# A change to a kernel

A Trainium2 kernel in Tile for eight cores. Each change is traced through the code before it is run; then its result is given, and at the end why.

## The inputs

From the reference program:

~~~python
kernel_name = 'mk_decoder_postln_d1_seqx_r8_d3d1ed'
~~~

The reference program's inputs, by name, type and shape, before any split over the cores:

~~~text
x: bfloat16 [64, 64, 256]
ctx_2048: bfloat16 [64, 64, 256]
L0_attn_qkv_w: bfloat16 [768, 256]
L0_attn_qkv_b: bfloat16 [768]
L0_attn_out_w: bfloat16 [256, 256]
L0_attn_out_b: bfloat16 [256]
L0_attn_alibi_slopes: bfloat16 [16]
L0_xattn_Wh: bfloat16 [2, 128, 128]
L0_xattn_wg_w: bfloat16 [256, 256]
L0_xattn_wo_w: bfloat16 [256, 256]
L0_xattn_gn_gamma: bfloat16 [256]
L0_xattn_gn_beta: bfloat16 [256]
L0_ffn_gate_w: bfloat16 [64, 256]
L0_ffn_experts_w1: bfloat16 [64, 176, 256]
L0_ffn_experts_w2: bfloat16 [64, 256, 176]
L0_ffn_shared_gate_up: bfloat16 [704, 256]
L0_ffn_shared_down: bfloat16 [256, 352]
~~~

## The kernel

This version passes the check below. Parts that the changes do not touch are left out, as marked.

~~~python
import contextlib
import math
import ml_dtypes
import numpy as np
import concourse.bass as bass
import concourse.tile as tile
from concourse import mybir
from concourse.libnrt import ArmIdentity, get_dma_mask_from_physical
AXES = ("core_a", "core_b", "hbm")
BF = mybir.dt.bfloat16
F32 = mybir.dt.float32
ALU = mybir.AluOpType
ACT = mybir.ActivationFunctionType
AX = mybir.AxisListType
NEG = -1.0e9
def input_shard_spec():
    return {
        "x": (AXES, None, None),
        "ctx_2048": (AXES, None, None),
        "L0_ffn_experts_w1": (AXES, None, None),
        "L0_ffn_experts_w2": (AXES, None, None),
    }
def _tables():
# ... lines 24 to 33 left out
    on = np.zeros((128, 2, 32))
# ... lines 35 to 55 left out
    par = (p // 16) % 2
# ... lines 57 to 60 left out
    D = np.where(expo[None] <= 0, gam[:, None, None] ** expo[None], 0.0)
    D = D / np.sqrt(D.sum(-1))[:, None, :] / math.sqrt(128.0)
# ... lines 63 to 70 left out
        res.append((np.concatenate(parts, axis=1).astype(dt), offs))
    return res
def kernel(tc, ins, outs):
    nc = tc.nc
    out = outs[0]
    GROUPS = [list(range(8))]
    tabs = _tables()
    dram = [nc.inline_tensor(tb, name="tbl%d" % i) for i, (tb, _) in enumerate(tabs)]
    with contextlib.ExitStack() as outer:
# ... lines 80 to 82 left out
        ep = early.enter_context(tc.sbuf_pool(name="early", bufs=1))
        pp = early.enter_context(tc.psum_pool(name="ps", bufs=6))
        pwp = early.enter_context(tc.psum_pool(name="pw", bufs=1))
        def ps(dt=F32):
            return pp.tile([128, 512 if dt == F32 else 1024], dt, name="ps", tag="ps")
        def pw(dt=F32):
            return pwp.tile([128, 2, 512 if dt == F32 else 1024], dt, name="pw", tag="pw")
        nc.scalar.preload_act_table_set("natural_log_exp_and_others")
        wall = cp.tile([128, 8, 5888], BF, name="wall")
        sall = cp.tile([128, 8, 64], F32, name="sall")
        x_sb = ep.tile([128, 4, 256], BF, name="x_sb", tag="g7")
        nc.sync.dma_start(out=x_sb[:], in_=ins["x"][:, :, :].rearrange("b (s t) d -> (b s) t d", t=4))
        Ts = [(cp if i in (0, 2) else ep).tile([128, tb.shape[1]], BF if i < 3 else F32, name="T%d" % i) for i, (tb, _) in enumerate(tabs)]
        TO = {n: (i, a, b) for i, (_, o) in enumerate(tabs) for n, (a, b) in o.items()}
        def tb_(n):
            i, a, b = TO[n]
            return Ts[i][:, a:b]
        nc.scalar.dma_start(out=Ts[0][:], in_=dram[0][:, :])
        wqkv = ep.tile([128, 6, 256], BF, name="wqkv", tag="g12")
        nc.sync.dma_start(out=wqkv[:], in_=ins["L0_attn_qkv_w"][:, :].rearrange("(c p) h -> p c h", p=128))
        slop = ep.tile([128, 16], BF, name="slop")
        nc.scalar.dma_start(out=slop[:], in_=ins["L0_attn_alibi_slopes"][:].rearrange("(o n) -> o n", o=1).broadcast_to([128, 16]))
        rows = ep.tile([6, 128], BF, name="rows")
        nc.scalar.dma_start(out=rows[:], in_=ins["L0_attn_qkv_b"][:].rearrange("(m p) -> m p", p=128))
        nc.sync.dma_start(out=Ts[3][:], in_=dram[3][:, :])
        orow = ep.tile([1, 256], BF, name="orow")
        nc.sync.dma_start(out=orow[:], in_=ins["L0_attn_out_b"][:].rearrange("(o n) -> o n", o=1))
        w1a = ep.tile([128, 8, 256], BF, name="w1a", tag="g4")
        w1b = ep.tile([96, 4, 256], BF, name="w1b")
# ... lines 112 to 115 left out
        w2n = ep.tile([128, 2, 8, 176], BF, name="w2n", tag="g6")
# ... lines 117 to 119 left out
        outw = ep.tile([128, 2, 256], BF, name="outw")
        nc.sync.dma_start(out=outw[:], in_=ins["L0_attn_out_w"][:, :].rearrange("(c p) h -> p c h", p=128))
        ctx_sb = ep.tile([128, 4, 256], BF, name="ctx_sb")
        nc.sync.dma_start(out=ctx_sb[:], in_=ins["ctx_2048"][:, :, :].rearrange("(t b) s d -> (b s) t d", b=2))
        wh = ep.tile([128, 2, 128], BF, name="wh")
        nc.sync.dma_start(out=wh[:], in_=ins["L0_xattn_Wh"][:, :, :].rearrange("h d e -> d h e"))
        wg = ep.tile([128, 2, 256], BF, name="wg")
        nc.sync.dma_start(out=wg[:], in_=ins["L0_xattn_wg_w"][:, :].rearrange("(c p) h -> p c h", p=128))
        wo = ep.tile([128, 2, 256], BF, name="wo")
        nc.sync.dma_start(out=wo[:], in_=ins["L0_xattn_wo_w"][:, :].rearrange("(c p) h -> p c h", p=128))
        gnb = ep.tile([128, 2, 256], BF, name="gnb")
        nc.sync.dma_start(out=gnb[:, 0, :], in_=ins["L0_xattn_gn_gamma"][:].rearrange("(o n) -> o n", o=1).broadcast_to([128, 256]))
        nc.sync.dma_start(out=gnb[:, 1, :], in_=ins["L0_xattn_gn_beta"][:].rearrange("(o n) -> o n", o=1).broadcast_to([128, 256]))
        gate = ep.tile([64, 256], BF, name="gate")
        nc.sync.dma_start(out=gate[:], in_=ins["L0_ffn_gate_w"][:, :])
        sgu = ep.tile([128, 2, 3, 256], BF, name="sgu")
# ... lines 136 to 139 left out
        sdn = ep.tile([128, 2, 352], BF, name="sdn")
        nc.sync.dma_start(out=sdn[:], in_=ins["L0_ffn_shared_down"][:, :].rearrange("(c p) i -> p c i", p=128))
        nc.sync.dma_start(out=Ts[2][:], in_=dram[2][:, :])
        ident = tb_("ident")
        ones = cp.tile([1, 128], BF, name="ones")
        nc.vector.memset(ones[:], 1.0)
        onec = cp.tile([128, 1], BF, name="onec")
        nc.vector.memset(onec[:], 1.0)
        vP = ep.tile([128, 4, 8, 64], BF, name="vP", tag="g5")
        nc.gpsimd.memset(vP[:], 0.0)
        eps = cp.tile([128, 2], F32, name="eps")
        nc.gpsimd.memset(eps[:, 0:1], 1e-5)
        nc.gpsimd.memset(eps[:, 1:2], 1e-3)
        ev = [0]
        def evac(out_ap, in_ap, eng=None):
            ev[0] += 1
            e = eng or ("v" if ev[0] % 2 else "s")
            if e == "v":
                nc.vector.tensor_copy(out_ap, in_ap)
            else:
                nc.scalar.copy(out_ap, in_ap)
        def trans(dst, s):
            np_ = s.shape[0]
            nc.tensor.transpose(dst, s, ident[0:np_, 0:np_])
        order = contextlib.ExitStack()
        order.enter_context(tc.manual_schedule(engines={mybir.EngineType.PE}))
        warm = ep.tile([128, 512], BF, name="warm", tag="g2")
        nc.gpsimd.memset(warm[:], 0.0)
        wt = pw()
        for _ in range(7):
            nc.tensor.matmul(wt[:, 0], lhsT=warm[:, 0:128], rhs=warm[:], start=True, stop=True)
        xT = ep.tile([128, 2, 512], BF, name="xT", tag="g8")
        for c in range(2):
            t = ps(BF)
            for tt in range(4):
                trans(t[:, tt * 128:(tt + 1) * 128], x_sb[:, tt, c * 128:(c + 1) * 128])
            evac(xT[:, c].rearrange("p (n t) -> p t n", t=4), t[:, 0:512].rearrange("p (t n) -> p t n", t=4), "vs"[c])
        wqT = ep.tile([128, 2, 6, 128], BF, name="wqT", tag="g14")
        for mp in range(3):
            t = ps(BF)
            tv = t[:, 0:512].rearrange("p (c m n) -> p c m n", c=2, m=2)
            for m2 in range(2):
                for c in range(2):
                    trans(tv[:, c, m2], wqkv[:, mp * 2 + m2, c * 128:(c + 1) * 128])
            evac(wqT[:, :, mp * 2:mp * 2 + 2, :], tv, "vsv"[mp])
        t = ps(BF)
        trans(t[:, 0:6], rows[0:6, :])
        bcol = ep.tile([128, 6], F32, name="bcol")
        nc.vector.tensor_copy(bcol[:], t[:, 0:6])
        bvc = ep.tile([128, 2], BF, name="bvc")
        nc.vector.tensor_copy(bvc[:], t[:, 4:6])
        qbs = ep.tile([128, 2, 2], F32, name="qbs")
        nc.vector.tensor_tensor(qbs[:], bcol[:, 0:2].unsqueeze(2).to_broadcast([128, 2, 2]),
                                tb_("par").unsqueeze(1).to_broadcast([128, 2, 2]), ALU.mult)
        qE = ep.tile([128, 2, 8, 2, 64], BF, name="qE", tag="g3")
        kT = ep.tile([128, 2, 512], BF, name="kT", tag="g11")
        par = tb_("par")
        for which in range(2):
            for c in range(2):
                m = which * 2 + c
                t = ps()
                for hc in range(2):
                    nc.tensor.matmul(t[:], lhsT=wqT[:, hc, m, :], rhs=xT[:, hc, :], start=hc == 0, stop=hc == 1)
                tv = t[:].rearrange("p (b q) -> p b q", b=8)
                if which == 0:
                    nc.vector.tensor_scalar(qE[:, c, :, 0, :], tv, bcol[:, c:c + 1], par[:, 0:1], ALU.add, ALU.mult)
                    nc.scalar.activation(qE[:, c, :, 1, :], tv, ACT.Identity, bias=qbs[:, c, 1:2], scale=par[:, 1:2])
                elif c == 0:
                    nc.vector.tensor_scalar(kT[:, c, :], t[:], bcol[:, 2:3], None, ALU.add)
                else:
                    nc.scalar.activation(kT[:, c, :], t[:], ACT.Identity, bias=bcol[:, 3:4])
        wmine = cp.tile([128, 4, 1472], BF, name="wmine", tag="g0")
        nc.gpsimd.memset(wmine[:, :, 1216:1472], 0.0)
        def weights1(g, e_):
            m2 = slice(2 * g, 2 * g + 2)
            t = pw(BF)
            for hc in range(2):
                for a in range(4):
                    trans(t[:, hc, a * 128:(a + 1) * 128], w1a[:, 4 * g + a, hc * 128:(hc + 1) * 128])
                for m in range(2):
                    trans(t[:, hc, 512 + m * 96:608 + m * 96], w1b[:, 2 * g + m, hc * 128:(hc + 1) * 128])
            for hc in range(2):
                evac(wmine[:, m2, hc * 352:hc * 352 + 256], t[:, hc, 0:512].rearrange("p (m n) -> p m n", m=2), e_[hc])
                evac(wmine[:, m2, hc * 352 + 256:hc * 352 + 352], t[:, hc, 512:704].rearrange("p (m n) -> p m n", m=2), e_[hc])
        def weights2(g, e_):
            m2 = slice(2 * g, 2 * g + 2)
            t = pw(BF)
            for a in range(4):
                for c in range(2):
                    trans(t[:, 0, (a * 2 + c) * 128:(a * 2 + c + 1) * 128], w2n[:, c, 4 * g + a, 0:128])
            for m in range(2):
                for c in range(2):
                    for e2 in range(2):
                        nc.tensor.transpose(t[64 * e2:64 * e2 + 48, 1, m * 256 + c * 128:m * 256 + (c + 1) * 128], w2n[:, c, 4 * g + 2 * m + e2, 128:176],
                                            ident, tile_position=(0, 64 * e2))
            evac(wmine[:, m2, 704:1216], t[:, 0].rearrange("p (m n) -> p m n", m=2), e_[0])
            for e2 in range(2):
                P = slice(64 * e2, 64 * e2 + 48)
                evac(wmine[P, m2, 1216:1472], t[P, 1, 0:512].rearrange("p (m n) -> p m n", m=2), e_[1])
        biasS = ep.tile([128, 4, 2, 64], BF, name="biasS")
        biasT = ep.tile([128, 4, 2, 2, 64], BF, name="biasT")
        tmpS = ep.tile([128, 4, 2, 64], F32, name="tmpS", tag="g13")
        tmpT = ep.tile([128, 4, 2, 2, 64], F32, name="tmpT", tag="g1")
        slv = slop[:].rearrange("p (c j r) -> p j c r", c=2, j=4)
        with tc.high_priority():
            for pr in range(2):
                P = slice(64 * pr, 64 * pr + 64)
                nc.vector.tensor_tensor(tmpS[P], slv[P, :, :, pr].unsqueeze(3).to_broadcast([64, 4, 2, 64]),
                                        tb_("relS")[P].unsqueeze(1).unsqueeze(1).to_broadcast([64, 4, 2, 64]), ALU.mult)
            nc.vector.tensor_tensor(biasS[:], tmpS[:], tb_("negS").unsqueeze(1).unsqueeze(1).to_broadcast([128, 4, 2, 64]), ALU.add)
# ... lines 250 to 254 left out
        mneg = ep.tile([128, 4, 2, 8], BF, name="mneg")
        def scores(bh):
            tv = []
            for jj in range(4):
                tv.append(ps()[:].rearrange("p (c b k) -> p c b k", c=2, b=4))
                nc.tensor.matmul(tv[jj], lhsT=ident, rhs=biasS[:, jj, :, :].unsqueeze(2).to_broadcast([128, 2, 4, 64]), start=True, stop=False, skip_group_check=True)
            for c in range(2):
                for b4 in range(4):
                    b = bh * 4 + b4
                    for jj in range(4):
                        rp = slice(32 * jj, 32 * jj + 32)
                        nc.tensor.matmul(tv[jj][:, c, b4, :], lhsT=qE[rp, c, b].rearrange("p r q -> p (r q)"), rhs=kT[rp, c, b * 64:(b + 1) * 64],
                                         start=False, stop=True, skip_group_check=True, tile_position=(32 * jj, 0))
            for jj in range(4):
                nc.vector.tensor_reduce(mneg[:, jj, :, bh * 4:(bh + 1) * 4], tv[jj], axis=AX.X, op=ALU.max, negate=True)
        PT = ep.tile([128, 4, 2, 2, 2, 2, 64], BF, name="PT", tag="g2")
        selm = tb_("selm").rearrange("p (j f n) -> p j f n", j=4, f=2)
        def scores_t(hf):
            tt_ = []
            for jj in range(4):
                tt_.append(ps())
                nc.tensor.matmul(tt_[jj][:].rearrange("p (c b n) -> p c b n", c=2, b=2), lhsT=ident,
                                 rhs=biasT[:, jj, :, :, :].rearrange("p c r q -> p c (r q)").unsqueeze(2).to_broadcast([128, 2, 2, 128]),
                                 start=True, stop=False, skip_group_check=True)
            for c in range(2):
                for b2 in range(2):
                    for bp in range(2):
                        b = hf * 4 + b2 * 2 + bp
                        for jj in range(4):
                            rp = slice(32 * jj, 32 * jj + 32)
                            o = tt_[jj][64 * bp:64 * bp + 64, (c * 2 + b2) * 128:(c * 2 + b2 + 1) * 128]
                            nc.tensor.matmul(o, lhsT=kT[rp, c, b * 64:(b + 1) * 64], rhs=qE[rp, c, b].rearrange("p r q -> p (r q)"),
                                             start=False, stop=False, skip_group_check=True, tile_position=(32 * jj, 64 * bp))
            return tt_
        def soft(hf, tt_):
            for jj in range(4):
                nc.tensor.matmul(tt_[jj][:], lhsT=selm[0:64, jj, hf, :], rhs=Rm[:].rearrange("p f n -> p (f n)"), start=False, stop=True, skip_group_check=True)
                nc.scalar.activation(PT[:, jj, hf].rearrange("p c b r q -> p (c b r q)"), tt_[jj][:], ACT.Exp)
        weights1(0, "ss")
        scores(0)
        weights2(0, "ss")
        scores(1)
        y = cp.tile([128, 4, 256], BF, name="y")
        cctx = tc.collective(replica_groups=GROUPS, shared_outs=[wall[:], sall[:]], sems=3)
        cc = cctx.__enter__()
        cc.remote_dma_broadcast_einops(wall[:, :, 0:2944], wmine[:, 0:2, :].rearrange("p m n -> p (m n)"), remote_sem=cc.sems[0], repeat="R p f -> S p R f")
        cc.wait_inc(cc.sems[0], 16, acquire=[wall[:, :, 0:2944]])
        wqv = wqT[:].rearrange("p c m n -> p c (m n)")
        t = pw()
        for tt in range(4):
            for hc in range(2):
                nc.tensor.matmul(t[:, tt // 2, (tt % 2) * 256:(tt % 2 + 1) * 256], lhsT=xT[:, hc, tt * 128:(tt + 1) * 128], rhs=wqv[:, hc, 512:768],
                                 start=tt % 2 == 0 and hc == 0, stop=hc == 1, skip_group_check=True)
        tv = t[:].rearrange("p a (b j r d) -> p a b j r d", b=2, r=2, d=16)
        vv = vP[:].rearrange("p (a b) j (r e d) -> p a b j r e d", a=2, r=2, e=2)
        for r_ in range(2):
            for a_ in range(2):
                nc.scalar.copy(vv[:, a_, :, :, r_, r_, :], tv[:, a_, :, :, r_, :])
        owT = ep.tile([128, 2, 256], BF, name="owT")
        t = ps(BF)
        for c in range(2):
            for m in range(2):
                trans(t[:, (c * 2 + m) * 128:(c * 2 + m + 1) * 128], outw[:, m, c * 128:(c + 1) * 128])
        evac(owT[:].rearrange("p c n -> p (c n)"), t[:, 0:512], "v")
        t = ps()
        for c in range(2):
            nc.tensor.matmul(t[0:1, 0:256], lhsT=bvc[:, c:c + 1], rhs=owT[:, c, :], start=c == 0, stop=False, skip_group_check=True)
        nc.tensor.matmul(t[0:1, 0:256], lhsT=ones[:, 0:1], rhs=orow[:], start=False, stop=True, skip_group_check=True)
        brow = ep.tile([1, 256], BF, name="brow")
        nc.vector.tensor_copy(brow[:], t[0:1, 0:256])
        st0 = scores_t(0)
        mt = ps(BF)
        nc.tensor.transpose(mt[0:64, 0:128], mneg[:].rearrange("p j c b -> p (j c b)"), ident)
        Rm = ep.tile([64, 4, 128], BF, name="Rm")
        nc.vector.tensor_tensor(Rm[:], mt[0:64, 0:128].unsqueeze(1).to_broadcast([64, 4, 128]),
                                tb_("maskR")[0:64].unsqueeze(2).to_broadcast([64, 4, 128]), ALU.mult)
        soft(0, st0)
        st1 = scores_t(1)
        soft(1, st1)
        cT = ep.tile([128, 2, 512], BF, name="cT", tag="g12")
        t = pw(BF)
        for c in range(2):
            for tt in range(4):
                trans(t[:, c, tt * 128:(tt + 1) * 128], ctx_sb[:, tt, c * 128:(c + 1) * 128])
        for h in range(2):
            trans(t[:, h, 512:640], wh[:, h, :])
        evac(cT[:], t[:, :, 0:512], "v")
        whT = ep.tile([128, 2, 128], BF, name="whT")
        evac(whT[:], t[:, :, 512:640], "v")
        oT = ep.tile([128, 2, 8, 64], BF, name="oT", tag="g10")
        onesP = tb_("onesP").rearrange("p (r n) -> p r n", r=2)
        def pv_half(hf):
            db = [ps(), ps()]
            ob = [ps(), ps()]
            for par_ in range(2):
                for jj in range(4):
                    for bp in range(2):
                        P = slice(64 * bp, 64 * bp + 64)
                        nc.tensor.matmul(db[bp][32 * jj:32 * jj + 32, 0:256].rearrange("p (f q) -> p f q", f=4),
                                         lhsT=onesP[P, par_, :],
                                         rhs=PT[P, jj, hf, :, :, par_, :].rearrange("p c b q -> p (c b) q"),
                                         start=par_ == 0, stop=False, skip_group_check=True, tile_position=(64 * bp, 32 * jj))
            for c in range(2):
                for b2 in range(2):
                    for par_ in range(2):
                        for jj in range(4):
                            for bp in range(2):
                                P = slice(64 * bp, 64 * bp + 64)
                                nc.tensor.matmul(ob[bp][32 * jj:32 * jj + 32, (c * 2 + b2) * 64:(c * 2 + b2 + 1) * 64],
                                                 lhsT=vP[P, hf * 2 + b2, c * 4 + jj, par_ * 32:par_ * 32 + 32],
                                                 rhs=PT[P, jj, hf, c, b2, par_, :],
                                                 start=c == 0 and b2 == 0 and par_ == 0, stop=False, skip_group_check=True, tile_position=(64 * bp, 32 * jj))
            for bp in range(2):
                rc = wp.tile([128, 256], F32, name="rc")
                nc.scalar.activation(rc[:], db[bp][:, 0:256], ACT.Ln)
                nc.scalar.activation(rc[:], rc[:], ACT.Exp, scale=-1.0)
                nc.vector.tensor_tensor(oT[:, :, bass.ds(hf * 4 + bp, 2, 2), :], ob[bp][:, 0:256].rearrange("p (c b q) -> p c b q", c=2, b=2),
                                        rc[:].rearrange("p (c b q) -> p c b q", c=2, b=2), ALU.mult)
        pv_half(0)
        K1 = ep.tile([128, 2, 512], BF, name="K1", tag="g14")
        t = pw()
        for h in range(2):
            nc.tensor.matmul(t[:, h], lhsT=wh[:, h, :], rhs=cT[:, h], start=True, stop=True)
        evac(K1[:], t[:], "v")
        zb = [ps(), ps()]
        zs = []
        for t in range(4):
            o = zb[t // 2][:, (t % 2) * 256:(t % 2 + 1) * 256]
            nc.tensor.matmul(o, lhsT=ident, rhs=x_sb[:, t, :], start=t % 2 == 0, stop=False, skip_group_check=True)
            nc.tensor.matmul(o, lhsT=ones[:], rhs=brow[:], start=False, stop=False, skip_group_check=True)
            zs.append(o)
        pv_half(1)
        K2 = ep.tile([128, 2, 512], BF, name="K2", tag="g3")
        t = pw()
        for h in range(2):
            nc.tensor.matmul(t[:, h], lhsT=whT[:, h, :], rhs=K1[:, h], start=True, stop=True)
        evac(K2[:], t[:], "v")
        V = ep.tile([128, 2, 512], BF, name="V", tag="g13")
        t = pw()
        for b in range(8):
            for h in range(2):
                nc.tensor.matmul(t[64 * h:64 * h + 64, b // 4, (b % 4) * 128:(b % 4 + 1) * 128], lhsT=cT[:, h, b * 64:(b + 1) * 64], rhs=wh[:, h, :],
                                 start=b % 4 == 0, stop=True, skip_group_check=True, tile_position=(0, 64 * h))
        evac(V[:], t[:], "v")
        oTf = oT[:].rearrange("p c b q -> p c (b q)")
        def stats(pieces, e, nm):
            res = []
            for g in range(0, 4, 2):
                mv = wp.tile([128, 2, 2], F32, name="mv" + nm)
                for i in range(2):
                    n = len(pieces[g + i])
                    st = wp.tile([128, n, 6], F32, name="st%d" % n)
                    for k_, p_ in enumerate(pieces[g + i]):
                        nc.vector.bn_stats(st[:, k_, :], p_)
                    nc.vector.bn_aggr(mv[:, i, :], st[:].rearrange("p n s -> p (n s)"))
                r = wp.tile([128, 2], F32, name="rstd" + nm)
                nc.scalar.activation(r[:], mv[:, :, 1], ACT.Ln, bias=eps[:, e:e + 1])
                nc.scalar.activation(r[:], r[:], ACT.Exp, scale=-0.5)
                res.append((mv, r))
            return res
        def negmr(mv, r, nm):
            m = wp.tile([128, 2], F32, name="nmr" + nm)
            nc.vector.scalar_tensor_tensor(m[:], mv[:, :, 0], -1.0, r[:], ALU.mult, ALU.mult)
            return m
        def layernorm(zs, o16, nm):
            for g, (mv, r) in enumerate(stats([[z] for z in zs], 0, nm)):
                m = negmr(mv, r, nm)
                nc.vector.tensor_scalar(o16[:, 2 * g, :], zs[2 * g], mv[:, 0, 0:1], r[:, 0:1], ALU.subtract, ALU.mult)
                nc.scalar.activation(o16[:, 2 * g + 1, :], zs[2 * g + 1], ACT.Identity, bias=m[:, 1:2], scale=r[:, 1:2])
        for t in range(4):
            for c in range(2):
                nc.tensor.matmul(zs[t], lhsT=oTf[:, c, t::4], rhs=owT[:, c], start=False, stop=c == 1, skip_group_check=True)
        x1b = ep.tile([128, 4, 256], BF, name="x1b")
        layernorm(zs, x1b, "1")
        x1T = ep.tile([128, 2, 4, 2, 64], BF, name="x1T", tag="g9")
        for c in range(2):
            t = ps(BF)
            for tt in range(4):
                trans(t[:, tt * 128:(tt + 1) * 128], x1b[:, tt, c * 128:(c + 1) * 128])
            tv = t[:, 0:512].rearrange("p (t h b s) -> p t h b s", t=4, h=2, b=4)
            for bh in range(2):
                evac(x1T[:, c, :, bh, :].rearrange("p b (s t) -> p t b s", t=4), tv[:, :, bh], "vs"[bh])
        smine = ep.tile([128, 64], F32, name="smine")
        sp = ps()
        for b in range(8):
            for h in range(2):
                nc.tensor.matmul(sp[64 * h:64 * h + 64, 0:64], lhsT=K2[:, h, b * 64:(b + 1) * 64], rhs=x1T[:, h, b % 4, b // 4, :],
                                 start=b == 0, stop=b == 7, skip_group_check=True, tile_position=(0, 64 * h))
        nc.vector.tensor_tensor(smine[:], sp[:, 0:64], tb_("dnT"), ALU.mult)
        cc.remote_dma_broadcast_einops(sall[:], smine[:], remote_sem=cc.sems[2], repeat="R p f -> S p R f")
        cc.wait_inc(cc.sems[2], 16, acquire=[sall[:]], block_collective=True)
        weights1(1, "sv")
        Wga = ep.tile([128, 4, 256], BF, name="Wga", tag="g12")
        Wgm = ep.tile([128, 4, 256], BF, name="Wgm", tag="g3")
        Wbt = ep.tile([128, 4, 256], BF, name="Wbt", tag="g4")
        for half in range(2):
            t = ps()
            for t2 in range(2):
                tt = half * 2 + t2
                for c in range(2):
                    nc.tensor.matmul(t[:, t2 * 256:(t2 + 1) * 256], lhsT=x1T[:, c, tt].rearrange("p h s -> p (h s)"), rhs=wg[:, c, :], start=t2 == 0 and c == 0, stop=c == 1, skip_group_check=True)
            nc.scalar.activation(Wga[:, half * 2:half * 2 + 2].rearrange("p t n -> p (t n)"), t[:], ACT.Relu)
        nc.vector.tensor_tensor(Wgm[:], Wga[:], gnb[:, 0, :].unsqueeze(1).to_broadcast([128, 4, 256]), ALU.mult)
        nc.vector.tensor_tensor(Wbt[:], Wga[:], gnb[:, 1, :].unsqueeze(1).to_broadcast([128, 4, 256]), ALU.mult)
        weights2(1, "sv")
        WbT = ep.tile([128, 2, 2, 4, 64], BF, name="WbT")
        for c in range(2):
            t = ps(BF)
            for tt in range(4):
                trans(t[:, tt * 128:(tt + 1) * 128], Wbt[:, tt, c * 128:(c + 1) * 128])
            evac(WbT[:, c].rearrange("p h b s -> p b h s"), t[:, 0:512].rearrange("p (b h s) -> p b h s", b=4, h=2), "vs"[c])
        WbTf = WbT[:].rearrange("p c h b s -> p c (h b s)")
        cc.remote_dma_broadcast_einops(wall[:, :, 2944:5888], wmine[:, 2:4, :].rearrange("p m n -> p (m n)"), remote_sem=cc.sems[1], repeat="R p f -> S p R f")
        cc.wait_inc(cc.sems[1], 16, acquire=[wall[:, :, 2944:5888]])
        cctx.__exit__(None, None, None)
        zb = [ps(), ps()]
        zs = []
        for t in range(4):
            o = zb[t // 2][:, (t % 2) * 256:(t % 2 + 1) * 256]
            nc.tensor.matmul(o, lhsT=ident, rhs=x1b[:, t, :], start=t % 2 == 0, stop=False, skip_group_check=True)
            for c in range(2):
                nc.tensor.matmul(o, lhsT=WbTf[:, c, t::4], rhs=wo[:, c, :], start=False, stop=False, skip_group_check=True)
            zs.append(o)
        gT = cp.tile([128, 2, 64], BF, name="gT")
        sguT = cp.tile([128, 2, 2, 352], BF, name="sguT")
        t = pw(BF)
        for hc in range(2):
            tv = t[:, hc, 0:704].rearrange("p (g i) -> p g i", g=2)
            for g in range(2):
                for k in range(3):
                    n = 128 if k < 2 else 96
                    trans(tv[:, g, k * 128:k * 128 + n], sgu[0:n, g, k, hc * 128:(hc + 1) * 128])
            trans(t[:, hc, 704:768], gate[:, hc * 128:(hc + 1) * 128])
        evac(sguT[:].rearrange("p h g i -> p h (g i)"), t[:, :, 0:704])
        evac(gT[:].rearrange("p c (m r e) -> p c m r e", m=4, r=8), t[:, :, 704:768].rearrange("p c (r m e) -> p c m r e", r=8, m=4))
        sdT = cp.tile([128, 3, 256], BF, name="sdT")
        t = pw(BF)
        tv = t[:, 0, 0:768].rearrange("p (k h) -> p k h", k=3)
        for k in range(3):
            n = 128 if k < 2 else 96
            for c in range(2):
                trans(tv[0:n, k, c * 128:(c + 1) * 128], sdn[:, c, k * 128:k * 128 + n])
        evac(sdT[:, 0:2], tv[:, 0:2])
        evac(sdT[0:96, 2], tv[0:96, 2])
        ssum = ep.tile([128, 64], F32, name="ssum")
        nc.vector.tensor_reduce(ssum[:], sall[:].rearrange("p r f -> p f r"), axis=AX.X, op=ALU.add)
        AT = ep.tile([128, 64], BF, name="AT")
        sneg = ep.tile([128, 64], F32, name="sneg")
        nc.vector.tensor_scalar(sneg[:], ssum[:], -1.0, 1.0, ALU.mult, ALU.max)
        nc.vector.tensor_tensor(AT[:], ssum[:], sneg[:], ALU.max)
        ob = pw()
        for bh in range(2):
            for h in range(2):
                P = slice(64 * h, 64 * h + 64)
                nc.tensor.matmul(ob[64 * bh:64 * bh + 64, h, :], lhsT=AT[P, :], rhs=V[P, bh, :], start=True, stop=True, skip_group_check=True, tile_position=(64 * h, 64 * bh))
        u = ep.tile([128, 4, 256], BF, name="u", tag="g1")
        G = ep.tile([128, 4, 256], BF, name="G", tag="g7")
        uv = u[:].rearrange("p t (h e) -> p t h e", h=2)
        for g, (mv, r) in enumerate(stats([[ob[:, h, t * 128:(t + 1) * 128] for h in range(2)] for t in range(4)], 1, "g")):
            m = negmr(mv, r, "g")
            for i in range(2):
                t = 2 * g + i
                nc.scalar.activation(uv[:, t], ob[:, :, t * 128:(t + 1) * 128], ACT.Identity, bias=m[:, i:i + 1], scale=r[:, i:i + 1])
            nc.vector.tensor_tensor(G[:, 2 * g:2 * g + 2], u[:, 2 * g:2 * g + 2], Wgm[:, 2 * g:2 * g + 2], ALU.mult)
        GT = ep.tile([128, 2, 2, 4, 64], BF, name="GT", tag="g8")
        for g in range(0, 4, 2):
            t = ps(BF)
            for c in range(2):
                for i in range(2):
                    trans(t[:, (c * 2 + i) * 128:(c * 2 + i + 1) * 128], G[:, g + i, c * 128:(c + 1) * 128])
            for c in range(2):
                evac(GT[:, c, :, g:g + 2, :].rearrange("p h b s -> p b h s"),
                     t[:, c * 256:(c + 1) * 256].rearrange("p (b h s) -> p b h s", b=2, h=2), "vs"[c])
        GTf = GT[:].rearrange("p c h b s -> p c (h b s)")
        for t in range(4):
            for c in range(2):
                nc.tensor.matmul(zs[t], lhsT=GTf[:, c, t::4], rhs=wo[:, c, :], start=False, stop=c == 1, skip_group_check=True)
        x2b = cp.tile([128, 4, 256], BF, name="x2b")
        layernorm(zs, x2b, "2")
        x2T = cp.tile([128, 2, 4, 128], BF, name="x2T")
        for g in range(0, 4, 2):
            t = ps(BF)
            for c in range(2):
                for i in range(2):
                    trans(t[:, (c * 2 + i) * 128:(c * 2 + i + 1) * 128], x2b[:, g + i, c * 128:(c + 1) * 128])
            evac(x2T[:, :, g:g + 2, :], t[:, 0:512].rearrange("p (c i n) -> p c i n", c=2, i=2), "v")
        x2Tf = x2T[:].rearrange("p c t n -> p c (t n)")
        order.close()
        comb = cp.tile([128, 4, 64], BF, name="comb")
        lt = ps()
        lg = lt[:, 0:256].rearrange("p (t e) -> p t e", t=4)
        for t in range(4):
            for c in range(2):
                nc.tensor.matmul(lg[:, t], lhsT=x2T[:, c, t, :], rhs=gT[:, c, :], start=t == 0 and c == 0, stop=c == 1, skip_group_check=True)
        m8 = ep.tile([128, 4, 8], F32, name="m8")
        for t in range(4):
            nc.vector.max(m8[:, t, :], lg[:, t])
        ee = ep.tile([128, 4, 64], F32, name="ee")
        nc.vector.tensor_tensor(ee[:], lg, m8[:, :, 0:1].to_broadcast([128, 4, 64]), ALU.subtract)
        nc.scalar.activation(ee[:], ee[:], ACT.Exp)
        mk = cp.tile([128, 4, 64], BF, name="mk")
        nc.vector.tensor_tensor(mk[:], lg, m8[:, :, 5:6].to_broadcast([128, 4, 64]), ALU.is_ge)
        nc.vector.tensor_tensor(ee[:], ee[:], mk[:], ALU.mult)
        sm = ep.tile([128, 4], F32, name="sm")
        nc.vector.tensor_reduce(sm[:], ee[:], axis=AX.X, op=ALU.add)
# ... lines 560 to 563 left out
        rk = cp.tile([128, 4, 64], BF, name="rk")
# ... lines 565 to 571 left out
        def rot(dt=F32):
            return pr.tile([128, 512 if dt == F32 else 1024], dt, name="rot", tag="rot")
        acc = [pa.tile([128, 512], F32, name="acc%d" % t)[:, 0:256] for t in range(4)]
        iota = tb_("iota").rearrange("p (s e) -> p s e", s=32)
        w1v = wall[:].rearrange("p r (m n) -> p r m n", m=4)
        def build_sel(q, rk_):
            E = slice(16 * q, 16 * q + 16)
            sel = fp.tile([128, 4, 32, 16], BF, name="sel", bufs=3)
            nc.vector.tensor_tensor(sel[:], iota.unsqueeze(1).to_broadcast([128, 4, 32, 16]),
                                    rk_[:, :, E].unsqueeze(2).to_broadcast([128, 4, 32, 16]), ALU.is_equal)
            sw = fp.tile([128, 4, 32, 16], BF, name="sw", bufs=3)
            (nc.vector if q == 0 else nc.gpsimd).tensor_tensor(sw[:], sel[:], comb[:, :, E].unsqueeze(2).to_broadcast([128, 4, 32, 16]), ALU.mult)
            return sel, sw
        def gather(g, sel):
            e0 = g % 2 * 8
            xg = fp.tile([128, 2, 8, 128], BF, name="xg")
            for hc in range(2):
                for th in range(2):
                    t = rot()
                    for i in range(2):
                        nc.tensor.matmul(t[:, i * 256:(i + 1) * 256], lhsT=x2b[:, 2 * th + i, hc * 128:(hc + 1) * 128], rhs=sel[:, 2 * th + i, :, e0:e0 + 8],
                                         start=i == 0, stop=True, skip_group_check=True)
                    evac(xg[:, hc, :, th * 64:th * 64 + 64].rearrange("p e (t s) -> p e t s", t=2),
                         t[:].rearrange("p (t s e) -> p e t s", t=2, s=32), "vs"[hc])
            return xg
        def sel_t(g, sw):
            e0 = g % 2 * 8
            st = fp.tile([128, 8, 128], BF, name="selT")
            t = rot(BF)
            for e in range(8):
                for tt in range(4):
                    nc.tensor.transpose(t[32 * tt:32 * tt + 32, e * 128:(e + 1) * 128], sw[:, tt, :, e0 + e], ident, tile_position=(0, 32 * tt))
            evac(st[:].rearrange("p e n -> p (e n)"), t[:], "v")
            return st
        def w_of(g, e):
            return w1v[:, 4 * (g % 2) + e // 2, g // 2, :]
        def up(g, xg):
            hA = fp.tile([128, 8, 128], BF, name="hA")
            hB = fp.tile([128, 4, 128], BF, name="hB")
# ... lines 611 to 628 left out
        def down(g, hs):
            hA, hB = hs
            ys = fp.tile([128, 8, 256], BF, name="ys")
            for half in range(2):
# ... lines 633 to 638 left out
                for i in range(2):
                    for e2 in range(2):
                        P = slice(64 * e2, 64 * e2 + 48)
# ... lines 642 to 647 left out
        def combine(st, ys, last=False):
            for e in range(8):
                for t in range(4):
                    P = slice(32 * t, 32 * t + 32)
                    nc.tensor.matmul(acc[t], lhsT=st[P, e, :], rhs=ys[P, e, :], start=False, stop=last and e == 7, skip_group_check=True, tile_position=(32 * t, 0))
        def routed(gs, rk_):
            sels = {}
            def sel_of(g):
                if g // 2 not in sels:
                    sels[g // 2] = build_sel(g // 2, rk_)
                return sels[g // 2]
# ... lines 659 to 680 left out
        for k in range(3):
# ... lines 682 to 686 left out
            sg = fp.tile([128, 512], BF, name="sg")
            nc.scalar.activation(sg[0:n], pg[0:n, :], ACT.Silu)
            hs_ = fp.tile([128, 512], BF, name="hs")
# ... lines 690 to 693 left out
        cmax = cp.tile([1, 4], F32, name="cmax")
        nc.vector.tensor_reduce(cmax[:], ct[0:1, 0:256].rearrange("p (t q e) -> p q t e", t=4, q=4), axis=AX.XY, op=ALU.max)
        c1 = cp.tile([1, 1], F32, name="c1")
        nc.vector.tensor_reduce(c1[:], cmax[:], axis=AX.X, op=ALU.max)
        ci = cp.tile([1, 5], mybir.dt.int32, name="ci")
# ... lines 699 to 701 left out
        with tc.If(call > 32, preferred_fallthrough_block=False):
            rkx = [cp.tile([128, 4, 64], BF, name="rkx%d" % r) for r in range(3)]
# ... lines 704 to 714 left out
        mhalf = cp.tile([128, 1], F32, name="mhalf")
        nc.gpsimd.memset(mhalf[:], -0.5)
        yall = cp.tile([128, 8, 1024], BF, name="yall", tag="g0")
        nc.gpsimd.memset(yall[:], 0.0)
        ov = out[:, :, :].rearrange("(r b) (s t) d -> (b s) r t d", r=8, t=4)
        with tc.collective(replica_groups=GROUPS, shared_outs=[yall[:]], sems=4) as cc:
            mvs, rs3 = [], []
            for t in range(4):
                mv = wp.tile([128, 2], F32, name="mv3", bufs=4)
                r = wp.tile([128, 1], F32, name="rstd3", bufs=4)
                st = wp.tile([128, 6], F32, name="st3", bufs=4)
# ... lines 726 to 729 left out
                if t % 2:
                    m = wp.tile([128, 1], F32, name="nmr3")
# ... lines 732 to 735 left out
            for t in range(4):
                H = slice(256 * t, 256 * t + 256)
                for arm in tc.SwitchCoreId([mybir.EngineType.Pool], n=128):
# ... lines 739 to 743 left out
                    if rank == 0:
                        total = sum(bin(get_dma_mask_from_physical(c.pa.phys, dst.phys)).count("1") for c in chip)
                        cc.wait_inc(cc.sems[t], total, acquire=[yall[:, :, H]])
                nc.sync.dma_start(out=ov[:, :, t, :], in_=yall[:, :, H])
~~~

## The check

Each version is built for the chip and then run in the instruction-level simulator with its race detector on. The run must end, and the outputs must be finite and agree with the reference within bounds. A version can fail by a data race, a semaphore race, a deadlock, NaN or inf, wrong values, a read of memory that it has not written, or a refusal by the build. The simulator fills memory that was never written with NaN and refuses most reads of bytes that still belong to an earlier tile. Tile gives a tile its slot at its first write; tiles of one tag take their slots in the order in which the code first writes them, while other ready work may be reordered; a deadlock over slots is found when the kernel is built.

## Change 1, to the kernel above

~~~diff
--- before.py
+++ after.py
@@ -164,9 +164,9 @@
         order = contextlib.ExitStack()
         order.enter_context(tc.manual_schedule(engines={mybir.EngineType.PE}))
         warm = ep.tile([128, 512], BF, name="warm", tag="g2")
-        nc.gpsimd.memset(warm[:], 0.0)
+        nc.vector.memset(warm[:], 0.0)
         wt = pw()
-        for _ in range(7):
+        for _ in range(6):
             nc.tensor.matmul(wt[:, 0], lhsT=warm[:, 0:128], rhs=warm[:], start=True, stop=True)
         xT = ep.tile([128, 2, 512], BF, name="xT", tag="g8")
         for c in range(2):
@@ -201,11 +201,15 @@
                 for hc in range(2):
                     nc.tensor.matmul(t[:], lhsT=wqT[:, hc, m, :], rhs=xT[:, hc, :], start=hc == 0, stop=hc == 1)
                 tv = t[:].rearrange("p (b q) -> p b q", b=8)
-                if which == 0:
-                    nc.vector.tensor_scalar(qE[:, c, :, 0, :], tv, bcol[:, c:c + 1], par[:, 0:1], ALU.add, ALU.mult)
-                    nc.scalar.activation(qE[:, c, :, 1, :], tv, ACT.Identity, bias=qbs[:, c, 1:2], scale=par[:, 1:2])
-                elif c == 0:
-                    nc.vector.tensor_scalar(kT[:, c, :], t[:], bcol[:, 2:3], None, ALU.add)
+                if c == 0:
+                    if which == 0:
+                        for r_ in range(2):
+                            nc.vector.tensor_scalar(qE[:, c, :, r_, :], tv, bcol[:, c:c + 1], par[:, r_:r_ + 1], ALU.add, ALU.mult)
+                    else:
+                        nc.vector.tensor_scalar(kT[:, c, :], t[:], bcol[:, 2:3], None, ALU.add)
+                elif which == 0:
+                    for r_ in range(2):
+                        nc.scalar.activation(qE[:, c, :, r_, :], tv, ACT.Identity, bias=qbs[:, c, r_:r_ + 1], scale=par[:, r_:r_ + 1])
                 else:
                     nc.scalar.activation(kT[:, c, :], t[:], ACT.Identity, bias=bcol[:, 3:4])
         wmine = cp.tile([128, 4, 1472], BF, name="wmine", tag="g0")
@@ -299,6 +303,7 @@
         cc = cctx.__enter__()
         cc.remote_dma_broadcast_einops(wall[:, :, 0:2944], wmine[:, 0:2, :].rearrange("p m n -> p (m n)"), remote_sem=cc.sems[0], repeat="R p f -> S p R f")
         cc.wait_inc(cc.sems[0], 16, acquire=[wall[:, :, 0:2944]])
+        st0 = scores_t(0)
         wqv = wqT[:].rearrange("p c m n -> p c (m n)")
         t = pw()
         for tt in range(4):
@@ -310,6 +315,12 @@
         for r_ in range(2):
             for a_ in range(2):
                 nc.scalar.copy(vv[:, a_, :, :, r_, r_, :], tv[:, a_, :, :, r_, :])
+        mt = ps(BF)
+        nc.tensor.transpose(mt[0:64, 0:128], mneg[:].rearrange("p j c b -> p (j c b)"), ident)
+        Rm = ep.tile([64, 4, 128], BF, name="Rm")
+        nc.vector.tensor_tensor(Rm[:], mt[0:64, 0:128].unsqueeze(1).to_broadcast([64, 4, 128]),
+                                tb_("maskR")[0:64].unsqueeze(2).to_broadcast([64, 4, 128]), ALU.mult)
+        soft(0, st0)
         owT = ep.tile([128, 2, 256], BF, name="owT")
         t = ps(BF)
         for c in range(2):
@@ -322,14 +333,12 @@
         nc.tensor.matmul(t[0:1, 0:256], lhsT=ones[:, 0:1], rhs=orow[:], start=False, stop=True, skip_group_check=True)
         brow = ep.tile([1, 256], BF, name="brow")
         nc.vector.tensor_copy(brow[:], t[0:1, 0:256])
-        st0 = scores_t(0)
-        mt = ps(BF)
-        nc.tensor.transpose(mt[0:64, 0:128], mneg[:].rearrange("p j c b -> p (j c b)"), ident)
-        Rm = ep.tile([64, 4, 128], BF, name="Rm")
-        nc.vector.tensor_tensor(Rm[:], mt[0:64, 0:128].unsqueeze(1).to_broadcast([64, 4, 128]),
-                                tb_("maskR")[0:64].unsqueeze(2).to_broadcast([64, 4, 128]), ALU.mult)
-        soft(0, st0)
+        t = ps()
+        nc.tensor.matmul(t[:, 0:256], lhsT=ones[:], rhs=brow[:], start=True, stop=True)
+        xb = ep.tile([128, 4, 256], BF, name="xb")
+        nc.vector.tensor_tensor(xb[:], x_sb[:], t[:, 0:256].unsqueeze(1).to_broadcast([128, 4, 256]), ALU.add)
         st1 = scores_t(1)
+        weights1(1, "vv")
         soft(1, st1)
         cT = ep.tile([128, 2, 512], BF, name="cT", tag="g12")
         t = pw(BF)
@@ -371,31 +380,21 @@
                 nc.vector.tensor_tensor(oT[:, :, bass.ds(hf * 4 + bp, 2, 2), :], ob[bp][:, 0:256].rearrange("p (c b q) -> p c b q", c=2, b=2),
                                         rc[:].rearrange("p (c b q) -> p c b q", c=2, b=2), ALU.mult)
         pv_half(0)
+        zb = [ps(), ps()]
+        zs = [zb[t // 2][:, (t % 2) * 256:(t % 2 + 1) * 256] for t in range(4)]
+        for g in range(2):
+            nc.tensor.matmul(zb[g][:], lhsT=ident, rhs=xb[:, 2 * g:2 * g + 2, :].rearrange("p t d -> p (t d)"), start=True, stop=False, skip_group_check=True)
         K1 = ep.tile([128, 2, 512], BF, name="K1", tag="g14")
         t = pw()
         for h in range(2):
             nc.tensor.matmul(t[:, h], lhsT=wh[:, h, :], rhs=cT[:, h], start=True, stop=True)
         evac(K1[:], t[:], "v")
-        zb = [ps(), ps()]
-        zs = []
-        for t in range(4):
-            o = zb[t // 2][:, (t % 2) * 256:(t % 2 + 1) * 256]
-            nc.tensor.matmul(o, lhsT=ident, rhs=x_sb[:, t, :], start=t % 2 == 0, stop=False, skip_group_check=True)
-            nc.tensor.matmul(o, lhsT=ones[:], rhs=brow[:], start=False, stop=False, skip_group_check=True)
-            zs.append(o)
         pv_half(1)
         K2 = ep.tile([128, 2, 512], BF, name="K2", tag="g3")
         t = pw()
         for h in range(2):
             nc.tensor.matmul(t[:, h], lhsT=whT[:, h, :], rhs=K1[:, h], start=True, stop=True)
-        evac(K2[:], t[:], "v")
-        V = ep.tile([128, 2, 512], BF, name="V", tag="g13")
-        t = pw()
-        for b in range(8):
-            for h in range(2):
-                nc.tensor.matmul(t[64 * h:64 * h + 64, b // 4, (b % 4) * 128:(b % 4 + 1) * 128], lhsT=cT[:, h, b * 64:(b + 1) * 64], rhs=wh[:, h, :],
-                                 start=b % 4 == 0, stop=True, skip_group_check=True, tile_position=(0, 64 * h))
-        evac(V[:], t[:], "v")
+        evac(K2[:], t[:], "s")
         oTf = oT[:].rearrange("p c b q -> p c (b q)")
         def stats(pieces, e, nm):
             res = []
@@ -424,6 +423,14 @@
         for t in range(4):
             for c in range(2):
                 nc.tensor.matmul(zs[t], lhsT=oTf[:, c, t::4], rhs=owT[:, c], start=False, stop=c == 1, skip_group_check=True)
+        V = ep.tile([128, 2, 512], BF, name="V", tag="g13")
+        t = pw()
+        for b in range(8):
+            for h in range(2):
+                nc.tensor.matmul(t[64 * h:64 * h + 64, b // 4, (b % 4) * 128:(b % 4 + 1) * 128], lhsT=cT[:, h, b * 64:(b + 1) * 64], rhs=wh[:, h, :],
+                                 start=b % 4 == 0, stop=True, skip_group_check=True, tile_position=(0, 64 * h))
+        evac(V[:], t[:], "s")
+        weights2(1, "sv")
         x1b = ep.tile([128, 4, 256], BF, name="x1b")
         layernorm(zs, x1b, "1")
         x1T = ep.tile([128, 2, 4, 2, 64], BF, name="x1T", tag="g9")
@@ -443,7 +450,6 @@
         nc.vector.tensor_tensor(smine[:], sp[:, 0:64], tb_("dnT"), ALU.mult)
         cc.remote_dma_broadcast_einops(sall[:], smine[:], remote_sem=cc.sems[2], repeat="R p f -> S p R f")
         cc.wait_inc(cc.sems[2], 16, acquire=[sall[:]], block_collective=True)
-        weights1(1, "sv")
         Wga = ep.tile([128, 4, 256], BF, name="Wga", tag="g12")
         Wgm = ep.tile([128, 4, 256], BF, name="Wgm", tag="g3")
         Wbt = ep.tile([128, 4, 256], BF, name="Wbt", tag="g4")
@@ -456,7 +462,20 @@
             nc.scalar.activation(Wga[:, half * 2:half * 2 + 2].rearrange("p t n -> p (t n)"), t[:], ACT.Relu)
         nc.vector.tensor_tensor(Wgm[:], Wga[:], gnb[:, 0, :].unsqueeze(1).to_broadcast([128, 4, 256]), ALU.mult)
         nc.vector.tensor_tensor(Wbt[:], Wga[:], gnb[:, 1, :].unsqueeze(1).to_broadcast([128, 4, 256]), ALU.mult)
-        weights2(1, "sv")
+        cc.remote_dma_broadcast_einops(wall[:, :, 2944:5888], wmine[:, 2:4, :].rearrange("p m n -> p (m n)"), remote_sem=cc.sems[1], repeat="R p f -> S p R f")
+        cc.wait_inc(cc.sems[1], 16, acquire=[wall[:, :, 2944:5888]])
+        cctx.__exit__(None, None, None)
+        ssum = ep.tile([128, 64], F32, name="ssum")
+        nc.vector.tensor_reduce(ssum[:], sall[:].rearrange("p r f -> p f r"), axis=AX.X, op=ALU.add)
+        AT = ep.tile([128, 64], BF, name="AT")
+        sneg = ep.tile([128, 64], F32, name="sneg")
+        nc.vector.tensor_scalar(sneg[:], ssum[:], -1.0, 1.0, ALU.mult, ALU.max)
+        nc.vector.tensor_tensor(AT[:], ssum[:], sneg[:], ALU.max)
+        ob = pw()
+        for bh in range(2):
+            for h in range(2):
+                P = slice(64 * h, 64 * h + 64)
+                nc.tensor.matmul(ob[64 * bh:64 * bh + 64, h, :], lhsT=AT[P, :], rhs=V[P, bh, :], start=True, stop=True, skip_group_check=True, tile_position=(64 * h, 64 * bh))
         WbT = ep.tile([128, 2, 2, 4, 64], BF, name="WbT")
         for c in range(2):
             t = ps(BF)
@@ -464,9 +483,6 @@
                 trans(t[:, tt * 128:(tt + 1) * 128], Wbt[:, tt, c * 128:(c + 1) * 128])
             evac(WbT[:, c].rearrange("p h b s -> p b h s"), t[:, 0:512].rearrange("p (b h s) -> p b h s", b=4, h=2), "vs"[c])
         WbTf = WbT[:].rearrange("p c h b s -> p c (h b s)")
-        cc.remote_dma_broadcast_einops(wall[:, :, 2944:5888], wmine[:, 2:4, :].rearrange("p m n -> p (m n)"), remote_sem=cc.sems[1], repeat="R p f -> S p R f")
-        cc.wait_inc(cc.sems[1], 16, acquire=[wall[:, :, 2944:5888]])
-        cctx.__exit__(None, None, None)
         zb = [ps(), ps()]
         zs = []
         for t in range(4):
@@ -475,6 +491,15 @@
             for c in range(2):
                 nc.tensor.matmul(o, lhsT=WbTf[:, c, t::4], rhs=wo[:, c, :], start=False, stop=False, skip_group_check=True)
             zs.append(o)
+        u = ep.tile([128, 4, 256], BF, name="u", tag="g1")
+        G = ep.tile([128, 4, 256], BF, name="G", tag="g7")
+        uv = u[:].rearrange("p t (h e) -> p t h e", h=2)
+        for g, (mv, r) in enumerate(stats([[ob[:, h, t * 128:(t + 1) * 128] for h in range(2)] for t in range(4)], 1, "g")):
+            m = negmr(mv, r, "g")
+            for i in range(2):
+                t = 2 * g + i
+                nc.scalar.activation(uv[:, t], ob[:, :, t * 128:(t + 1) * 128], ACT.Identity, bias=m[:, i:i + 1], scale=r[:, i:i + 1])
+            nc.vector.tensor_tensor(G[:, 2 * g:2 * g + 2], u[:, 2 * g:2 * g + 2], Wgm[:, 2 * g:2 * g + 2], ALU.mult)
         gT = cp.tile([128, 2, 64], BF, name="gT")
         sguT = cp.tile([128, 2, 2, 352], BF, name="sguT")
         t = pw(BF)
@@ -496,26 +521,6 @@
                 trans(tv[0:n, k, c * 128:(c + 1) * 128], sdn[:, c, k * 128:k * 128 + n])
         evac(sdT[:, 0:2], tv[:, 0:2])
         evac(sdT[0:96, 2], tv[0:96, 2])
-        ssum = ep.tile([128, 64], F32, name="ssum")
-        nc.vector.tensor_reduce(ssum[:], sall[:].rearrange("p r f -> p f r"), axis=AX.X, op=ALU.add)
-        AT = ep.tile([128, 64], BF, name="AT")
-        sneg = ep.tile([128, 64], F32, name="sneg")
-        nc.vector.tensor_scalar(sneg[:], ssum[:], -1.0, 1.0, ALU.mult, ALU.max)
-        nc.vector.tensor_tensor(AT[:], ssum[:], sneg[:], ALU.max)
-        ob = pw()
-        for bh in range(2):
-            for h in range(2):
-                P = slice(64 * h, 64 * h + 64)
-                nc.tensor.matmul(ob[64 * bh:64 * bh + 64, h, :], lhsT=AT[P, :], rhs=V[P, bh, :], start=True, stop=True, skip_group_check=True, tile_position=(64 * h, 64 * bh))
-        u = ep.tile([128, 4, 256], BF, name="u", tag="g1")
-        G = ep.tile([128, 4, 256], BF, name="G", tag="g7")
-        uv = u[:].rearrange("p t (h e) -> p t h e", h=2)
-        for g, (mv, r) in enumerate(stats([[ob[:, h, t * 128:(t + 1) * 128] for h in range(2)] for t in range(4)], 1, "g")):
-            m = negmr(mv, r, "g")
-            for i in range(2):
-                t = 2 * g + i
-                nc.scalar.activation(uv[:, t], ob[:, :, t * 128:(t + 1) * 128], ACT.Identity, bias=m[:, i:i + 1], scale=r[:, i:i + 1])
-            nc.vector.tensor_tensor(G[:, 2 * g:2 * g + 2], u[:, 2 * g:2 * g + 2], Wgm[:, 2 * g:2 * g + 2], ALU.mult)
         GT = ep.tile([128, 2, 2, 4, 64], BF, name="GT", tag="g8")
         for g in range(0, 4, 2):
             t = ps(BF)
~~~

### Trace

1. Hunks in diff order.
 - Warm-up: the memset of `warm` (tag g2) moves to VectorE; 6 matmuls into `wt` instead of 7.
 - q/k evacuation: c == 0 goes to VectorE and c == 1 to ScalarE, each with both `r_`; touches `qE`, `kT`, `qbs`, `par`.
 - `scores_t(0)` moves ahead of the value projection; `mt`, `Rm` and `soft(0, st0)` move ahead of `owT`.
 - New `xb` [128,4,256] BF, one `ps` tile; `weights1(1, "vv")` goes between `scores_t(1)` and `soft(1)`.
 - `zb`/`zs` are opened after `pv_half(0)` by two 512-column matmuls from `xb`; the `x_sb` and `brow` matmuls go.
 - `K2` is evacuated by ScalarE; `V` (g13) moves after the `zs` matmuls; `weights2(1)` moves before `layernorm`.
 - The second wall broadcast and `cctx.__exit__` precede `WbT`; `ssum`, `AT`, `ob` follow the exit; `u`, `G` (g1, g7) precede `gT`.

2. Warm-up. Does any matmul read unwritten bytes? `nc.vector.memset(warm[:], 0.0)` covers all 512 columns, both operands lie inside, and `wt` is never read. `PT` takes g2 later, first written in `soft(0)`, after the warm matmuls in code order. Closed.

3. q evacuation. Is `qbs[:, c, 0:1]` defined? `qbs` is [128,2,2] and is written whole as `bcol[:, 0:2]` times `par`, so qbs[p,1,r] = b1·par[r]. ScalarE computes par[r]·t + b1·par[r], which equals (t + b1)·par[r], VectorE's form. All four (c, r) planes of `qE` are written: c=0 r=0,1 and c=1 r=0,1. `kT` c=0 and c=1 are as before. PSUM is readable by both engines, and each bank now has a single reader.

4. `ps` slots, six, around `scores_t(0)`. `scores(1)` holds 4; the first two of `st0` can take free slots, and the third waits for a `tensor_reduce` of `scores(1)`, which needs only matmuls already earlier on the PE. `st0` then holds 4. `mt` takes a fifth. The value projection uses `pw`, whose preceding tile is that of `weights2(0)`, freed by its evacuations. `Rm` on VectorE needs `mt`; `soft(0)` then needs `Rm`. `mneg` is full: `scores(0)` writes b 0..3, `scores(1)` writes b 4..7. No circle.

5. `soft(0)` before `owT`: `owT`'s `t`, the row tile, and the new `t` for `xb` need one slot each. At `scores_t(1)` four more are wanted; `st0` is freed by the Exp activations, which precede nothing they need. `weights1(1)` between `scores_t(1)` and `soft(1)` takes the single `pw` slot: its predecessor is the value projection, freed by four `nc.scalar.copy`. Its VectorE evacuations depend only on PE transposes already in order. The later `cT` tile waits on those. Closed.

6. `xb`. `t[:, 0:256]` = ones[1,128]ᵀ · brow[1,256], so every partition holds brow. `brow` is written by `tensor_copy` before. `tensor_tensor` takes one SBUF and one PSUM input, satisfying the Trainium skill's PSUM page, which allows VectorE at most one PSUM tensor input. The output is SBUF BF. The sum is rounded to bf16 once before the identity matmul, a relative error near 2⁻⁹, comparable with that of `x1b` after it. Is x_sb's tag reused too early? `G` (g7) is first written much later than `xb`. `xb` adds 2 KiB per partition; the total cannot be formed.

7. `zb` accumulation. Did removal of the per-half starts break a flag? Before, the first half had start=True and the second accumulated. Now one matmul of width 512 with start=True writes the whole bank: `xb[:, 2*g:2*g+2, :]` gives columns 0..255 = t 2g, 256..511 = t 2g+1, matching `zs[t]` = bank t//2, half t%2. The PSUM page says that `first_mm` clears the bank's bits and then sets those written, so the later `start=False` from `oTf` adds. 512 fp32 columns are exactly one bank. Between these, `pv_half(1)` uses other tiles.

8. `ps` count in `pv_half`. `pv_half(0)` holds 4, `zb` 2: six. `pv_half(1)` wants four, which come from `pv_half(0)`'s `db` and `ob`, released by Ln and by the multiply; neither waits for the later PE work. The six fit exactly. After this, `V` and `weights2` use only `pw`.

9. `pw` chain: K1 (VectorE), K2 (ScalarE), V (ScalarE), `weights2(1)`, then `ob`. Each release needs only an evacuation. K2 tag g3: `qE` is last read in `scores_t(1)`. K1 g14: `wqT` is last read by `wqv`. V g13: `tmpS` is read early. `cT` (g12) is last read by V, before `Wga` is written. `Wbt` (g4) comes after `w1a`'s last read in `weights1(1)`, now even earlier. `Wgm` follows K2's reads in `sp`.

10. Collective. Does the second broadcast read complete data? `wmine[:, 2:4]` gets 0:704 from `weights1(1)`, 704:1216 and 1216:1472 from `weights2(1)`, and the zero fill from the early memset; all precede the broadcast in code. The first broadcast reads `wmine[:, 0:2]`, disjoint. The order of sends remains sems 0, 2, 1, and each semaphore keeps its own wait of 16. `ssum` still follows the `acquire=[sall[:]]` wait and the exit.

11. PE now stalls at `ob` on `AT`, thus on every core's `smine`. Could cores wait on each other? The `smine` send and the wall send depend only on PE work before `ob`: `sp`, `weights1(1)`, `weights2(1)`, and the Wga matmuls. Hence all cores send before any stalls.

12. `ob` holds `pw` across `WbT` and the new `zb`, which use `ps` only. Next `pw` user is `gT`, after `u` in code; the release needs bn_stats and the `u` activations, no PE work. `zb` holds two `ps` with four spare for WbT and GT. `G` needs `Wgm`, written before; `u` on g1 follows `tmpT`'s readers. `V` is written before `ob`, `AT` before it too.

13. Python names: the list comprehension's `t` is local; `t` in the `u` loop is an integer, then rebound by `t = pw(BF)`. `Rm`, `st0` and `mt` each have a single definition left. `ev[0]` counts only shift engines for unnamed evacuations, harmless.

14. Weighing. No fault found. The riskiest new access is the held `ob` in the only `pw` slot with the PE in fixed order; it is closed by `u`'s activations preceding the `gT` transposes. The left-out lines and the unsummed SBUF total leave some doubt. The forecast is that the version passes.

Verdict before the run: it passes the check (chance of passing: 85 in 100).

### Result

The version passed the check.

## Why change 1 passed

A near version read memory that it had not written, or went out of bounds:

~~~text
concourse.bass_interp.WorkerFailure: Worker process crashed during simulation: 1 (exit code 1), 2 (exit code 1), 3 (exit code 1), 4 (exit code 1), 5 (exit code 1), 6 (exit code 1), 7 (exit code 1), 8 (exit code 1)
Worker 1 raised RuntimeError: Attempt to read data for psum tensor ps_458 (id: 29) accessed memory that's potentially conflicting with
- ps_340 (line 87, id: 20)
(The other workers' errors are in this exception's `raised`, and on stderr.)
~~~

From that version to this one:

~~~diff
--- before.py
+++ after.py
@@ -334,7 +334,8 @@
         brow = ep.tile([1, 256], BF, name="brow")
         nc.vector.tensor_copy(brow[:], t[0:1, 0:256])
-        nc.tensor.matmul(t[:, 256:512], lhsT=ones[:], rhs=brow[:], start=False, stop=True, skip_group_check=True)
+        t = ps()
+        nc.tensor.matmul(t[:, 0:256], lhsT=ones[:], rhs=brow[:], start=True, stop=True)
         xb = ep.tile([128, 4, 256], BF, name="xb")
-        nc.vector.tensor_tensor(xb[:], x_sb[:], t[:, 256:512].unsqueeze(1).to_broadcast([128, 4, 256]), ALU.add)
+        nc.vector.tensor_tensor(xb[:], x_sb[:], t[:, 0:256].unsqueeze(1).to_broadcast([128, 4, 256]), ALU.add)
         st1 = scores_t(1)
         weights1(1, "vv")
~~~

The easiest place to break is the PSUM tile that feeds `xb`. The passing version opens a fresh one with `t = ps()` and fills it with one matmul of `lhsT=ones[:]`, `start=True`, over `t[:, 0:256]`. That output covers 128 partitions. By the Trainium skill's PSUM page, a first matmul clears the written-bits of its whole bank on every 32-partition quadrant it writes, here all four, and it overwrites the columns that VectorE then reads.

The near version put the product in `t[:, 256:512]` of the row tile with `start=False`. That tile's only `start=True` matmul writes `t[0:1, 0:256]`, one partition, so its clear reached quadrant 0 alone. In quadrants 1 to 3 the bits stayed as an earlier tile in that bank left them. The page says a matmul without the flag adds where a bit is set, so old data would enter the sum. The message fits: a read for `ps_458` touched memory conflicting with `ps_340`. It names the two tiles but not the instruction; the accumulating matmul is the likely reader. The two versions differ only in these lines.

The earlier kernel added `brow` in `zs`, after an identity matmul with `start=True` over 128 partitions had cleared all four quadrants. The page's bit rule is the chip's, so the near version would likely give stale sums on it; that was not run.

The trace in hindsight. The forecast was right, but the deciding risk was only half closed. Step 6 established the operands and full-partition product for `xb` and never tested `start=True` or the bits by quadrant; step 7 applied that rule to `zb` only.

Step 7, "the second accumulated": the second half's first matmul met bits cleared by the first half's start and overwrote.

Step 11, "depend only on PE work before `ob`": the second wall send is also held by the Pool wait from `block_collective=True` on `cc.sems[2]`, and the Wga matmuls feed neither send. Its "all cores send before any stalls" is also too strong: a fast core can stall at `ob` before a slower one has sent. What stands is that no circle forms, since every core's `smine` send precedes that wait and needs nothing from `ob`.

The pass settles step 14's doubt on space, and bears out its closing of the held `pw` slot, for this build.

To carry over. When a matmul with `start=False` is added to a PSUM tile already in use, check that an earlier `start=True` matmul in that tile wrote every 32-partition quadrant the new output covers, not merely the same bank.
